# A change to a kernel

A Trainium2 kernel in raw Bass. Each change is traced through the code before it is run; then its result is given, and at the end why.

## The inputs

From the reference program:

~~~python
kernel_name = 'mk_adaln_attn_ffn_d1_seqx_r8_ce6c6a'
~~~

The reference program's inputs, by name, type and shape:

~~~text
x: float32 [32, 32, 512]
itok_B_0_15: int32 [32]
itok_B_78_3631: int32 [32]
L0_cond_weights: float32 [16, 32, 32]
L0_attn_Wq: float32 [512, 4096]
L0_attn_bq: float32 [4096]
L0_attn_Wk: float32 [512, 4096]
L0_attn_bk: float32 [4096]
L0_attn_Wv: float32 [512, 4096]
L0_attn_bv: float32 [4096]
L0_attn_Wo: float32 [4096, 512]
L0_attn_bo: float32 [512]
L0_attn_gq: float32 [4096]
L0_attn_gk: float32 [4096]
L0_cond2_log_dt: float32 [32]
L0_cond2_C: float32 [32, 64, 2]
L0_cond2_log_A_real: float32 [32, 64]
L0_cond2_A_imag: float32 [32, 64]
L0_cond2_D: float32 [32]
L0_ffn_gate: float32 [8, 16]
L0_ffn_kernel: float32 [512, 512]
L0_ffn_bias: float32 [512]
L0_ffn_lora_A: float32 [16, 32, 512]
L0_ffn_lora_B: float32 [16, 512, 32]
L0_ffn_lora_A_shared: float32 [32, 512]
L0_ffn_lora_B_shared: float32 [512, 32]
~~~

## The kernel

This version passes the check below. Parts that the changes do not touch are left out, as marked.

~~~python
import itertools
from contextlib import ExitStack
import concourse.bass as bass
from concourse import mybir
F32 = mybir.dt.float32
F32R = mybir.dt.float32r
I32 = mybir.dt.int32
ALU = mybir.AluOpType
ACT = mybir.ActivationFunctionType
AX_X = mybir.AxisListType.X
P = 128
BATCH, SEQ, FEAT = 32, 32, 512
TOK = BATCH * SEQ
HEADS, HD = 32, 128
INNER = HEADS * HD
KC = FEAT // P
G = TOK // P
MIX_ORDER = (0, 4, 1, 5, 2, 6, 3, 7)
BPG = P // SEQ
HALF = TOK // 2
QUAD = 4
NQ = HEADS // QUAD
NCOND, NLORA, RANK = 16, 16, 32
NSTATE = 64
CL, CA = 32, FEAT // 32
PADL = P + FEAT
# ... lines 27 to 38 left out
def build_program(nc, x, cond_idx, lengths, cond_w, wq, bq, wk, bk, wv, bv, wo, bo, gq, gk,
# ... lines 40 to 42 left out
    with ctx:
        def sb(name, shape, dt=F32, scope=ctx):
            return scope.enter_context(nc.sbuf_tensor(name, shape, dt))
        def sem(name):
            return ctx.enter_context(nc.semaphore(name))
# ... lines 48 to 61 left out
        gqk = sb("gqk", [P, HEADS])
        dqk = sb("dqk", [P, HEADS])
        inv_norm = sb("inv_norm", [P, G, 32])
        var_k = sb("var_k", [P, G, 32])
        var_q = sb("var_q", [P, G])
        row_max = sb("row_max", [P, QUAD * G])
        row_sum = sb("row_sum", [P, QUAD * G])
        row_inv = sb("row_inv", [P, QUAD * G])
# ... lines 70 to 75 stand in the diff
            return params[:, PARAM[name], :]
        def gap(kib):
            return (f"gap{next(gaps)}", [P, int(kib * KIB)], F32)
        gaps = itertools.count()
        (toep1,), (mix_hi, mix_lo) = overlay(
            [("toep1", [P, 16, 512], F32)],
            [("mix_hi", [P, KC, TOK], F32R), ("mix_lo", [P, KC, TOK], F32R)])
# ... lines 83 to 93 left out
        (mix_f,), (acc,) = overlay(
            [("mix_f", [P, KC, TOK], F32)],
            [("acc", [P, G, FEAT], F32)])
        (las_nat, las_t, lbs_nat, lbs_t, kzero), (sm_s, turns, prod), (y_tok, o_stage) = overlay(
            [("las_nat", [P, KC, 32], F32), ("las_t", [P, KC, RANK], F32),
             ("lbs_nat", [P, KC, RANK], F32), ("lbs_t", [P, KC, 32], F32), ("kzero", [32, P], F32)],
            [("sm_s", [P, QUAD, G, 32], F32), ("turns", [P, 16, 32], F32), ("prod", [P, 16, 32], F32)],
            [("y_tok", [P, 2, FEAT], F32), ("o_stage", [P, 2, FEAT], F32)])
# ... lines 102 to 107 stand in the diff
         (ffn_raw,),
         (t_hi, t_lo, w_raw0, w_hi0, w_lo0, w_raw1, w_hi1, w_lo1, qk_sb, sq, sumsq, bo_rows),
         (ffn_lo, ffn_hi, a_all, b_all, ax, fb_rows, mask, _, x2p, y_t, y_hi, y_lo),
# ... lines 111 to 116 stand in the diff
            [gap(16), ("a_turn", [P, G, KC, RANK], F32), ("b_turn", [P, G, KC, 32], F32)],
            [("ffn_raw", [P, KC, FEAT], F32)],
            [("t_hi", [P, KC, TOK], F32R), ("t_lo", [P, KC, TOK], F32R)] +
            [(f"w_{kind}{slot}", [P, n, 2 * HD], dt) for slot in range(2)
             for kind, n, dt in (("raw", 8, F32), ("hi", 7, F32R), ("lo", 7, F32R))] +
            [("qk_sb", [P, 2, 2, TOK], F32), ("sq", [P, 2, TOK], F32), ("sumsq", [P, 2, TOK], F32),
             ("bo_rows", [P, FEAT], F32)],
            [("ffn_lo", [P, KC, FEAT], F32R), ("ffn_hi", [P, KC, FEAT], F32R), ("a_all", [P, KC, G, 2 * RANK], F32),
# ... lines 125 to 134 left out
        def sm(name, lo=0, hi=P):
            return small[lo:hi, SM[name], :]
        x_in = [sem(f"x_in{n}") for n in range(4)]
        cond_in, prm_in, c_in, misc_in = sem("cond_in"), sem("prm_in"), sem("c_in"), sem("misc_in")
        c_dup = sem("c_dup")
        const_ok, sel_const = sem("const_ok"), sem("sel_const")
        condf_ok, hot_ok, mixt_ok = sem("condf_ok"), sem("hot_ok"), sem("mixt_ok")
        zero_ok = sem("zero_ok")
# ... lines 143 to 149 stand in the diff
        p1_mm, p2_mm, p3_mm, p4_mm, p5_mm, p6_mm, p7_mm = (sem(f"p{n}_mm") for n in range(1, 8))
        p1_ok, c11_ok, u2_ok, u3_ok, u4_ok, c12_ok, c22_ok, c21_ok = (
            sem(n) for n in ("p1_ok", "c11_ok", "u2_ok", "u3_ok", "u4_ok", "c12_ok", "c22_ok", "c21_ok"))
        q_sq, k_sq, q_ok, q_sum, k_sum = (sem(n) for n in ("q_sq", "k_sq", "q_ok", "q_sum", "k_sum"))
# ... lines 154 to 163 stand in the diff
        blocks_zero, soft, e_ok, p_ok = sem("blocks_zero"), sem("soft"), sem("e_ok"), sem("p_ok")
        toep_in0, toep_in1, ffn_in, bias_in = (sem(n) for n in ("toep_in0", "toep_in1", "ffn_in", "bias_in"))
        la_in, lb_in, gate_in, las_in, lbs_in = (sem(n) for n in ("la_in", "lb_in", "gate_in", "las_in", "lbs_in"))
        lora_tr, lora, turned, shared_out, lora_out = (sem(n) for n in ("lora_tr", "lora", "turned", "shared_out", "lora_out"))
        a_in, b_in, fhi_ok, flo_ok, yhi_ok, ylo_ok = (sem(n) for n in ("a_in", "b_in", "fhi_ok", "flo_ok", "yhi_ok", "ylo_ok"))
        mask_ok, x2p_ok, xt_mm = sem("mask_ok"), sem("x2p_ok"), sem("xt_mm")
        conv_mm, y_ok, ax_zero, ax_mm, ax_ok = (sem(n) for n in ("conv_mm", "y_ok", "ax_zero", "ax_mm", "ax_ok"))
        bias_ok = sem("bias_ok")
        turn_mm, yt_ok = sem("turn_mm"), sem("yt_ok")
        out_mm, out_ok = sem("out_mm"), sem("out_ok")
        out_dma = [sem("out_dma0"), sem("out_dma1")]
# ... lines 175 to 177 left out
        wv_cols = wv.rearrange("(c p) n -> p c n", p=P)
        wo_rows = wo.rearrange("(h d) n -> d h n", d=HD)
        def every_partition(ap, n, parts=P):
            return bass.AP(ap.tensor, 0, [[0, parts], [1, n]])
        def repeat(ap, axis, n):
            dims = [list(d) for d in ap.ap]
            dims.insert(axis, [0, n])
            return bass.AP(ap.tensor, ap.offset, dims)
# ... lines 186 to 194 left out
        def _(sp):
# ... lines 196 to 214 left out
            sp.wait_ge(tlo_ok, 4)
            sp.dma_start(acc[:], x_rows).then_inc(acc_in, 16)
            sp.wait_ge(lora_tr, 2)
            for c in range(KC):
                sp.dma_start(a_scr[:, c, :, 0:RANK], repeat(las_t[:, c, :], 1, G)).then_inc(shared_out, 16)
            for q in range(4):
                sp.dma_start(bs_scr.rearrange("r (c q o) -> q r c o", q=4, o=32)[q], lbs_t[quadrant(q)]).then_inc(shared_out, 16)
            sp.wait_ge(kzero_ok, 1)
            sp.dma_start(kpad[:, FEAT:], kzero[:, :]).then_inc(kpad_out, 16)
            with sp.Fori(3, HEADS // 2) as i:
# ... lines 225 to 232 stand in the diff
                sp.wait_ge(v_mm, t * G + G)
                load_v(t + 1)
                sp.wait_ge(wo_mm, t * G)
                load_o(t, wo_raw)
# ... lines 237 to 245 stand in the diff
            sp.wait_ge(tab_ok, 1)
            for c in range(KC):
                sp.dma_start(la_nat[quadrant(c)], lora_a[:, :, P * c:P * c + P].rearrange("n r f -> r n f")).then_inc(la_in, 16)
            load_pair(4)
            sp.wait_ge(kern_mm, 1)
            for c in range(KC):
# ... lines 252 to 255 left out
            sp.dma_start(kpad[:, 0:FEAT].rearrange("h (a c) -> a h c", a=CA), k_sb[:]).then_inc(kpad_out, 16)
            sp.wait_ge(v_mm, G * NQ)
            load_o(NQ - 1, wv_raw)
            sp.wait_ge(kpad_out, 32)
            sp.dma_start(toep1[:], bass.AP(kpad.tensor, 16 * PADL, [[1, P], [PADL, 16], [1, 512]])).then_inc(toep_in1, 16)
# ... lines 261 to 274 stand in the diff
            for k in range(2):
                lo = 2 * RANK * k
                sp.dma_start(b_all[lo:lo + RANK], bass.AP(bs_scr.tensor, 0, [[FEAT, RANK], [0, G // 2], [1, FEAT]])).then_inc(b_in, 16)
                sp.dma_start(b_all[lo + RANK:lo + 2 * RANK], b_scr.rearrange("r (j k) o -> k r j o", k=2)[k]).then_inc(b_in, 16)
            sp.wait_ge(wo_mm, G * NQ)
            sp.dma_start(fb_rows[:], every_partition(ffn_b, FEAT)).then_inc(bias_in, 16)
            for g in range(G):
                sp.wait_ge(out_ok, g + 1)
                sp.dma_start(out_rows[g], o_stage[:, g % 2, :]).then_inc(out_dma[g % 2], 16)
            for n in range(2):
                sp.wait_ge(out_dma[n], 16 * G // 2)
# ... lines 286 to 291 stand in the diff
            pool.wait_ge(sel_const, 1)
            gp.memset(ident[:], 0.0).then_inc(const_ok, 1)
            pool.wait_ge(const_ok, 1)
            gp.affine_select(out=ident[:], in_=ident[:], compare_op=ALU.not_equal, fill=1.0, base=0,
                             pattern=[[-1, P]], channel_multiplier=1).then_inc(const_ok, 1)
            def combine(h, slot, count, early=False):
                def part(name):
                    return w_raw[slot][:, W[name] + 1, :]
                if early:
                    done, base = ws_start, h * 4
                else:
                    done, base = ws_ok, h * 4 - 8
                    pool.wait_ge(wlo_ok, h - 1)
                pool.wait_ge(w_in[slot], count)
                gp.tensor_tensor(part("s1"), part("k1"), part("k2"), ALU.add).then_inc(done, 1)
                gp.tensor_tensor(part("s3"), part("q1"), part("k1"), ALU.subtract).then_inc(done, 1)
                pool.wait_ge(done, base + 2)
                gp.tensor_tensor(part("s2"), part("s1"), part("q1"), ALU.subtract).then_inc(done, 1)
                pool.wait_ge(done, base + 3)
                gp.tensor_tensor(part("s4"), part("q2"), part("s2"), ALU.subtract).then_inc(done, 1)
            def token_sums(n):
                b11, b12, b21, b22 = (mix_f[:, chunks, HALF * i + P * n:HALF * i + P * n + P]
                                      for chunks in (slice(0, 2), slice(2, 4)) for i in range(2))
                pool.wait_ge(mixf_ok, n + 1)
                pool.wait_ge(mixhi_ok, 2 * n + 2)
                gp.tensor_tensor(b11, b12, b11, ALU.subtract).then_inc(t_ok, 1)
                pool.wait_ge(t_ok, 4 * n + 1)
                gp.tensor_tensor(b12, b22, b12, ALU.subtract).then_inc(t_ok, 1)
                pool.wait_ge(t_ok, 4 * n + 2)
                gp.tensor_tensor(b22, b22, b11, ALU.subtract).then_inc(t_ok, 1)
                pool.wait_ge(t_ok, 4 * n + 3)
                gp.tensor_tensor(b21, b21, b22, ALU.subtract).then_inc(t_ok, 1)
            combine(0, 0, 32, early=True)
            pool.wait_ge(c_in, 16)
            for part in range(2):
                src = prm_nat[:, 9, :].rearrange("h (n two) -> h n two", two=2)[:, :, part]
                gp.tensor_copy(prm_nat[:, 7 + part, :].rearrange("h (d n) -> h d n", d=2),
                               repeat(src, 1, 2)).then_inc(c_dup, 1)
            gp.memset(ones[:], 1.0).then_inc(const_ok, 1)
            combine(1, 1, 32, early=True)
            for n in range(3):
                token_sums(n)
# ... lines 334 to 336 left out
                ins.then_inc(ssm, 1)
                pool.wait_ge(ssm, count[0])
            pool.wait_ge(prm_ok, 1)
# ... lines 340 to 350 stand in the diff
                step(gp.tensor_scalar(k, k, -MAGIC, None, ALU.add))
# ... lines 352 to 357 stand in the diff
                    step(gp.tensor_scalar(poly, poly, coeff, None, ALU.add))
                step(gp.tensor_scalar(k, k, 127.0, None, ALU.add))
                step(gp.tensor_scalar(k.bitcast(I32), k, 8388608.0, None, ALU.mult))
                step(gp.tensor_tensor(x, poly, k, ALU.mult))
            combine(2, 0, 64)
            step(gp.tensor_copy(sm("dt"), sm("log_dt")))
            exp_in_place(sm("dt"), sm("t0"), sm("t1"))
            combine(3, 1, 64)
            step(gp.tensor_copy(sm("ea"), param("log_a")))
            exp_in_place(sm("ea"), sm("t0"), sm("t1"))
            combine(4, 0, 96)
            step(gp.tensor_tensor(sm("t0"), sm("ea"), sm("dt"), ALU.mult))
            step(gp.tensor_scalar(sm("xr"), sm("t0"), -1.0, None, ALU.mult))
            step(gp.tensor_tensor(sm("th"), param("a_im"), sm("dt"), ALU.mult))
# ... lines 372 to 391 stand in the diff
            pool.wait_ge(c21_ok, HEADS)
            gp.memset(p_blocks[:], 0.0).then_inc(blocks_zero, 1)
            pool.wait_ge(p_ok, 1)
# ... lines 395 to 404 left out
            step(gp.tensor_tensor(expo[:], repeat(mult[:, 0:48], 2, 32), repeat(sm("xr"), 1, 48), ALU.mult))
# ... lines 406 to 422 left out
            step(gp.tensor_scalar(sm("t0"), sm("ex"), 1.0, None, ALU.add))
            step(gp.tensor_tensor(sm("t0"), sm("t0"), sm("thx"), ALU.mult))
            step(gp.tensor_tensor(sm("er"), sm("t0"), cos_th, ALU.mult))
            step(gp.tensor_tensor(sm("t1"), sin_half, sin_half, ALU.mult))
            step(gp.tensor_scalar(sm("t1"), sm("t1"), -2.0, None, ALU.mult))
            step(gp.tensor_tensor(sm("er"), sm("er"), sm("t1"), ALU.add))
            step(gp.tensor_tensor(sm("ei"), sm("ex"), sin_th, ALU.mult))
            step(gp.tensor_tensor(sm("t0"), sm("ei"), param("a_im"), ALU.mult))
            step(gp.tensor_tensor(sm("t1"), sm("er"), sm("ea"), ALU.mult))
            step(gp.tensor_tensor(sm("nr"), sm("t0"), sm("t1"), ALU.subtract))
            step(gp.tensor_tensor(sm("t0"), sm("er"), param("a_im"), ALU.mult))
            step(gp.tensor_tensor(sm("t1"), sm("ei"), sm("ea"), ALU.mult))
# ... lines 435 to 439 left out
            step(gp.tensor_tensor(sm("t0"), param("c_re"), sm("nr"), ALU.mult))
            step(gp.tensor_tensor(sm("t1"), param("c_im"), sm("ni"), ALU.mult))
            step(gp.tensor_tensor(sm("cr2"), sm("t0"), sm("t1"), ALU.subtract))
            step(gp.tensor_tensor(sm("t0"), param("c_re"), sm("ni"), ALU.mult))
            step(gp.tensor_tensor(sm("t1"), param("c_im"), sm("nr"), ALU.mult))
# ... lines 445 to 497 left out
        def _(pe):
            mm = nc.tensor.matmul
            def product3(out, terms, close=True):
                last = None
                for n, (lh, ll, rh, rl) in enumerate(terms):
                    mm(out, lh, rh, start=(n == 0), stop=False)
                    mm(out, lh, rl, start=False, stop=False)
                    last = mm(out, ll, rh, start=False, stop=(close and n == len(terms) - 1))
# ... lines 506 to 508 left out
            for n in range(2):
                last = mm(bank(n), onehot[:].rearrange("n q b -> n (q b)"), cond_nat[:, 512 * n:512 * n + 512],
# ... lines 511 to 513 left out
            for n, g in enumerate(MIX_ORDER):
# ... lines 515 to 519 left out
                for c in range(KC):
                    last = mm(bank(2 + n % 6)[:, P * c:P * c + P], x_nat[:, g, P * c:P * c + P],
# ... lines 522 to 527 left out
            for n in range(9):
                last = nc.tensor.transpose(bank(1)[:, 32 * n:32 * n + 32], prm_nat[:, n, :], ident[0:32, 0:32])
# ... lines 530 to 532 left out
            def product(n, block, slot, hi, lo, chunks, tok):
                last = None
                for i, c in enumerate(chunks):
# ... lines 536 to 539 left out
                    last = mm(bank(n), wl, hi[:, c, tok], start=False, stop=(i == 1))
# ... lines 541 to 555 left out
            def head_scores(h, slot):
# ... lines 557 to 560 left out
                for g in range(G):
                    last = mm(bank(6, 1024)[:, P * g:P * g + P], qk_sb[:, slot, 0, P * g:P * g + P],
# ... lines 563 to 607 left out
            def attend(t, first=False):
                pe.wait_ge(p_ok, t + 1)
                pe.wait_ge(v_ok, t * G + G)
                for u in range(8):
# ... lines 612 to 614 left out
                    for g in range(4 * half, 4 * half + 4):
                        last = mm(bank(2 + u % 4)[:, P * (g % 4):P * (g % 4) + P],
                                  v_sb[:, g, HD * h:HD * h + HD], p_blocks[:, h, g, :], start=True, stop=True)
                    last.then_inc(pv_mm, 1)
            def project_group(t, g, free=True, hi=wo_hi, lo=wo_lo):
                if free:
                    pe.wait_ge(acc_ok, t * 8 + (g - 1))
                tok = slice(P * g, P * g + P)
# ... lines 623 to 637 left out
            for n in range(2):
                last = mm(bank(2 + n), ones[:, :], sumsq[:, 1, HALF * n:HALF * n + HALF], start=True, stop=True)
            last.then_inc(vk_mm, 1)
            pe.wait_ge(q_sum, HEADS - 1)
            for g in range(G):
                last = mm(bank(5)[:, g:g + 1], sumsq[:, 0, P * g:P * g + P], ones[:, 0:1], start=True, stop=True)
# ... lines 644 to 654 left out
            def quad(t):
                attend(t)
                pe.wait_ge(wvlo_ok, t + 2)
                for g in range(G):
                    value_group(t + 1, g)
                project(t)
# ... lines 661 to 664 left out
            for h in range(SEQ):
                last = mm(bank(0, 1024)[0:CA, CL * h:CL * h + CL], u_tab[:, :, h], expo[:, 0:CL, h],
# ... lines 667 to 677 left out
            def transpose_x2(g):
# ... lines 679 to 681 left out
                for c in range(KC):
                    last = nc.tensor.transpose(bank(2 + g % 4)[:, P * c:P * c + P], acc[:, g, P * c:P * c + P],
# ... lines 684 to 694 left out
            def convolve(u):
# ... lines 696 to 702 left out
                for c in range(KC):
                    for q in range(BPG):
                        ch = 4 * u + q
                        last = mm(bank(2 + u % 2)[quadrant(q), P * c:FEAT], x2p[:, ch, c, :],
# ... lines 707 to 709 left out
            def turn(u):
# ... lines 711 to 714 left out
                for c in range(KC):
                    last = nc.tensor.transpose(bank(4 + u % 2)[:, P * c:P * c + P], y_tok[:, u % 2, P * c:P * c + P],
# ... lines 717 to 724 left out
            def down(j):
                if j >= 2:
                    pe.wait_ge(ax_ok, 2 * (j - 1))
                for c in range(KC):
                    last = mm(bank(4 + j % 2, 256), a_all[:, c, 2 * j:2 * j + 2, :].rearrange("p g r -> p (g r)"),
# ... lines 730 to 751 left out
        def _(act):
            sc = nc.scalar
# ... lines 754 to 775 left out
            def mix_out(n):
                tok = slice(P * MIX_ORDER[n], P * MIX_ORDER[n] + P)
# ... lines 778 to 781 left out
                sc.activation(mix_hi[:, :, tok], src, ACT.Copy).then_inc(mixhi_ok, 1)
# ... lines 783 to 789 left out
            sc.activation(params[:].rearrange("p n h -> p (n h)"), bank(1, 288), ACT.Copy).then_inc(prm_ok, 1)
            def bias(name, h):
                return params[:, PARAM[name], bass.ds(here(h), 1)]
            def halves(n):
# ... lines 794 to 800 stand in the diff
                dst = scores[:].rearrange("p h g k -> p (h g k)")[:, bass.ds(here(h) * (G * 32), G * 32)]
                for b in range(BPG):
                    src = bank(6, 1024)[quadrant(b), :].rearrange("p (g k) -> p g k", g=G)[:, :, quadrant(b)]
                    last = sc.activation(dst[quadrant(b), :].rearrange("p (g k) -> p g k", g=G), src, ACT.Copy)
                last.then_inc(s_ok, 1)
            def square_k(h, slot):
                act.wait_ge(c21_ok, h + 1)
                if isinstance(h, int) and h == 0:
                    out = sumsq[:, 1, :]
                else:
                    out = sq[:, 1, :]
                    if not (isinstance(h, int) and h == 1):
                        act.wait_ge(k_sum, h - 1)
                sc.activation(out, qk_sb[:, slot, 1, :], ACT.Square).then_inc(k_sq, 1)
# ... lines 815 to 826 left out
            def head(h, slot, last_head=False):
                first = isinstance(h, int) and h == 0
                if not (isinstance(h, int) and h < 2):
                    extract(h - 2)
                act.wait_ge(p1_mm, h + 1)
                sc.activation(qk_sb[:, slot, 1, halves(0)], bank(0), ACT.Identity, bias=bias("bk", h)).then_inc(p1_ok, 1)
                if first:
                    for n in range(4):
                        t_hi_out(n)
                else:
                    square_k(h - 1, 1 - slot)
                if last_head:
                    split_v0()
                else:
                    split_next(h, slot)
                act.wait_ge(c11_ok, h + 1)
                act.wait_ge(c12_ok, h + 1)
                if first:
                    sc.activation(sumsq[:, 0, :], qk_sb[:, slot, 0, :], ACT.Square).then_inc(q_sq, 1)
                else:
                    if not (isinstance(h, int) and h < 2):
# ... lines 848 to 857 stand in the diff
                for j in range(2):
# ... lines 859 to 866 stand in the diff
            def exp_scores(t):
                act.wait_ge(soft, t * 6 + 3)
                sc.activation(sm_s[:], sm_s[:], ACT.Exp).then_inc(e_ok, 1)
            def attn_out(t, units=range(8)):
                for u in units:
                    h, half = u % QUAD, u // QUAD
                    act.wait_ge(pv_mm, t * 8 + (u + 1))
                    at = here(t * QUAD + h)
                    sc.activation(attn_hi[:, h, HALF * half:HALF * half + HALF], bank(2 + u % 4), ACT.Identity,
                                  bias=params[:, PARAM["bv"], bass.ds(at, 1)]).then_inc(ahi_ok, 1)
            def split_o(t, hi=wo_hi, raw=wo_raw):
                act.wait_ge(wo_in, t * 16 + 16)
# ... lines 879 to 919 stand in the diff
            act.wait_ge(kern_mm, 1)
            act.wait_ge(soft, 6 * 4 + 1)
            sc.activation(k_sb[:].rearrange("a h c -> a (h c)"), bank(0, 1024)[0:CA, :], ACT.Copy).then_inc(kern_ok, 1)
            with act.Fori(4, NQ - 2) as t:
                quad(t)
                split_v(t + 2)
            quad(NQ - 2)
# ... lines 927 to 929 left out
            def x2_out(g):
                act.wait_ge(xt_mm, g + 1)
                sc.activation(x2p[:, :, :, BPG * g:BPG * g + BPG].rearrange("p s c b -> p c b s"),
                              bank(2 + g % 4).rearrange("p (c b s) -> p c b s", c=KC, b=BPG), ACT.Copy).then_inc(x2p_ok, 1)
# ... lines 934 to 938 left out
            for u in range(8):
                act.wait_ge(turn_mm, u + 1)
                part = slice(4 * u, 4 * u + 4)
# ... lines 942 to 945 left out
        def _(dve):
# ... lines 947 to 953 left out
            def split_lo(h, slot):
                dve.wait_ge(whi_ok, h + 1)
                v.tensor_tensor(w_lo[slot][:].rearrange("p b n -> p (b n)"),
                                w_raw[slot][:, 1:8, :].rearrange("p b n -> p (b n)"),
                                w_hi[slot][:].rearrange("p b n -> p (b n)").bitcast(F32), ALU.subtract).then_inc(wlo_ok, 1)
# ... lines 959 to 962 left out
            for b in range(BPG):
                last = v.tensor_copy(mix_w[quadrant(b), :, quadrant(b)],
                                     mix_t[quadrant(b)].rearrange("p d (g b) -> p g d b", b=BPG)[:, :, :, b])
            last.then_inc(mixw_ok, 1)
            def mix_out(n):
                tok = slice(P * MIX_ORDER[n], P * MIX_ORDER[n] + P)
                src = bank(2 + n % 6).rearrange("p (c t) -> p c t", c=KC)
                dve.wait_ge(mixhi_ok, n + 1)
                v.tensor_tensor(mix_lo[:, :, tok], src, mix_hi[:, :, tok].bitcast(F32), ALU.subtract).then_inc(mixlo_ok, 1)
                if n % 2 == 0:
                    v.tensor_copy(mix_f[:, :, tok], src).then_inc(mixf_ok, 1)
            for n in range(4):
                mix_out(n)
            split_lo(0, 0)
            for n in range(4, G):
                mix_out(n)
# ... lines 979 to 985 stand in the diff
            def post(n, h, slot):
                q1, q2 = (qk_sb[:, slot, 0, halves(i)] for i in range(2))
                k1, k2 = (qk_sb[:, slot, 1, halves(i)] for i in range(2))
                if n == "c11":
                    dve.wait_ge(p1_ok, h + 1)
                    dve.wait_ge(p2_mm, h + 1)
                    v.scalar_tensor_tensor(q1, bank(5), dqk[:, bass.ds(h, 1)], k1, ALU.add, ALU.add).then_inc(c11_ok, 1)
                elif n == "u2":
                    dve.wait_ge(c11_ok, h + 1)
                    dve.wait_ge(p6_mm, h + 1)
                    v.tensor_tensor(k1, bank(1), k1, ALU.add).then_inc(u2_ok, 1)
                elif n == "u4":
                    dve.wait_ge(u2_ok, h + 1)
                    dve.wait_ge(p5_mm, h + 1)
                    v.tensor_tensor(k2, bank(2), k1, ALU.add).then_inc(u4_ok, 1)
                elif n == "c12":
                    dve.wait_ge(u4_ok, h + 1)
                    dve.wait_ge(p3_mm, h + 1)
                    v.scalar_tensor_tensor(q2, bank(3), dqk[:, bass.ds(h, 1)], k2, ALU.add, ALU.add).then_inc(c12_ok, 1)
                elif n == "c22":
                    dve.wait_ge(c12_ok, h + 1)
                    dve.wait_ge(p7_mm, h + 1)
                    v.tensor_tensor(k2, bank(4), k2, ALU.add).then_inc(c22_ok, 1)
                elif n == "u3":
                    dve.wait_ge(u4_ok, h + 1)
                    v.tensor_tensor(k1, bank(4), k1, ALU.add).then_inc(u3_ok, 1)
                else:
                    dve.wait_ge(u3_ok, h + 1)
                    dve.wait_ge(p4_mm, h + 1)
                    v.tensor_tensor(k1, bank(1), k1, ALU.add).then_inc(c21_ok, 1)
            def add_squares(m, h, done, total):
                dve.wait_ge(done, h + 1)
# ... lines 1018 to 1053 stand in the diff
            dve.wait_ge(lbs_in, 16)
            v.transpose(lbs_t[:], lbs_nat[:]).then_inc(lora_tr, 1)
            with dve.Fori(1, HEADS // 2 - 1) as i:
                for j in range(2):
                    head(i * 2 + j, j)
            head(HEADS - 2, 0)
            head(HEADS - 1, 1, last_head=True)
# ... lines 1061 to 1064 left out
            for b in range(BPG):
                src = bank(2, 1024)[quadrant(b), :].rearrange("p (g k) -> p g k", g=G)[:, :, quadrant(b)]
                v.tensor_scalar(var_k[quadrant(b)], src, 1.0 / INNER, RMS_EPS, ALU.mult, ALU.add).then_inc(var_ok, 1)
            dve.wait_ge(vq_mm, 1)
            v.tensor_scalar(var_q[:], bank(5, G), 1.0 / INNER, RMS_EPS, ALU.mult, ALU.add).then_inc(var_ok, 1)
# ... lines 1070 to 1086 left out
            def soft_max(t):
# ... lines 1088 to 1091 left out
                dve.wait_ge(soft, t * 6 + 1)
                v.tensor_reduce(row_max[:], flat(sm_s), AX_X, ALU.max).then_inc(soft, 1)
                dve.wait_ge(soft, t * 6 + 2)
                v.tensor_tensor(flat(sm_s), flat(sm_s), repeat(row_max[:], 2, 32), ALU.subtract).then_inc(soft, 1)
            def soft_norm(t):
                dve.wait_ge(e_ok, t + 1)
                v.tensor_reduce(row_sum[:], flat(sm_s), AX_X, ALU.add).then_inc(soft, 1)
                dve.wait_ge(soft, t * 6 + 4)
                v.reciprocal(row_inv[:], row_sum[:]).then_inc(soft, 1)
                dve.wait_ge(soft, t * 6 + 5)
                v.tensor_tensor(flat(sm_s), flat(sm_s), repeat(row_inv[:], 2, 32), ALU.mult).then_inc(soft, 1)
                dve.wait_ge(soft, t * 6 + 6)
                dve.wait_ge(pv_mm, t * 8) if not isinstance(t, int) or t > 0 else None
                for b in range(BPG):
                    last = v.transpose(p_blocks[quadrant(b), :, :, quadrant(b)].rearrange("p h g q -> p (h g) q"),
                                       sm_s[quadrant(b)].rearrange("p h g k -> p (h g) k"))
                last.then_inc(p_ok, 1)
# ... lines 1109 to 1114 stand in the diff
                    tok = slice(HALF * half, HALF * half + HALF)
                    dve.wait_ge(ahi_ok, t * 8 + (u + 1))
                    v.scalar_tensor_tensor(attn_lo[:, h, tok], bank(2 + u % 4),
                                           params[:, PARAM["bv"], bass.ds(t * QUAD + h, 1)],
                                           attn_hi[:, h, tok].bitcast(F32), ALU.add, ALU.subtract).then_inc(alo_ok, 1)
            def split_o(t, hi=wo_hi, lo=wo_lo, raw=wo_raw):
                dve.wait_ge(wohi_ok, t + 1)
                v.tensor_tensor(lo[:].rearrange("p h n -> p (h n)"), raw[:].rearrange("p h n -> p (h n)"),
                                hi[:].rearrange("p h n -> p (h n)").bitcast(F32), ALU.subtract).then_inc(wolo_ok, 1)
            def accumulate(t, groups, first=False):
                for g in groups:
                    dve.wait_ge(wo_mm, t * 8 + (g + 1))
                    if not first:
# ... lines 1128 to 1137 stand in the diff
                accumulate(t, (0, 1, 2), first)
                for c in range(KC):
                    if split:
# ... lines 1141 to 1147 stand in the diff
            quad(NQ - 2, split=False)
            attn_out(NQ - 1, range(4))
            split_o(NQ - 1, hi=wv_hi, lo=wv_lo, raw=wv_raw)
            attn_out(NQ - 1, range(4, 8))
# ... lines 1152 to 1156 left out
            v.tensor_tensor(ffn_lo[:].rearrange("p c n -> p (c n)"), ffn_raw[:].rearrange("p c n -> p (c n)"),
                            ffn_hi[:].rearrange("p c n -> p (c n)").bitcast(F32), ALU.subtract).then_inc(flo_ok, 1)
            dve.wait_ge(mask_ok, 2)
            def y_low(u):
                dve.wait_ge(yt_ok, u + 1)
                part = slice(4 * u, 4 * u + 4)
                v.tensor_tensor(y_lo[:, :, :, part], bank(4 + u % 2).rearrange("p (c s b) -> p c b s", c=KC, s=4),
                                y_hi[:, :, :, part].bitcast(F32), ALU.subtract).then_inc(ylo_ok, 1)
# ... lines 1165 to 1197 left out
def kernel(**inputs):
# ... lines 1199 to 1203 left out
    for name, key, shape, dt in _INS:
        arrays[f"in_{name}"] = np.ascontiguousarray(inputs[key]).reshape(shape)
        args[name] = nc.dram_tensor(f"in_{name}", shape, dt, kind="ExternalInput").ap()
    for name, shape in (("a_scr", (P, KC, G, 2 * RANK)), ("b_scr", (RANK, G, FEAT)), ("bs_scr", (RANK, FEAT))):
        args[name] = nc.dram_tensor(f"{name}_dram", shape, F32, kind="Internal").ap()
    args["kpad"] = nc.dram_tensor("kpad_dram", (SEQ, PADL), F32, kind="Internal").ap()
    args["out"] = nc.dram_tensor("out_dram", (TOK, FEAT), F32, kind="ExternalOutput").ap()
# ... lines 1211 to 1213 left out
~~~

## The check

Each version is built for the chip and then run in the instruction-level simulator with its race detector on. The run must end, and the outputs must be finite and agree with the reference within bounds. A version can fail by a data race, a semaphore race, a deadlock, NaN or inf, wrong values, a read of memory that it has not written, or a refusal by the build. The simulator fills memory that was never written with NaN and refuses most reads of bytes that still belong to an earlier tile.

## Change 1, to the kernel above

~~~diff
--- before.py
+++ after.py
@@ -70,6 +70,7 @@
         len_col = sb("len_col", [P, 1])
         len_row_i = sb("len_row_i", [P, 1], I32)
         d_rows = sb("d_rows", [CA, 32])
+        probe = sb("probe", [P, 1])
         gate_b = sb("gate_b", [P, G, NLORA])
         PARAM = dict(bq=0, bk=1, gq=2, gk=3, bv=4, log_a=5, a_im=6, c_re=7, c_im=8)
         def param(name):
@@ -102,6 +103,7 @@
         u_tab = prod
         ((_, x_nat),
          (wo_raw, _, wv_raw),
+         (_, wv_raw1),
          (_, ang, expo, mult, quarter, quarter_pi),
          (_, la_nat, lb_nat),
          (_, a_turn, b_turn),
@@ -111,6 +113,7 @@
          (wo_lo, wo_hi, _, wv_lo, wv_hi, v_sb, p_blocks, attn_hi, attn_lo)) = overlay(
             [gap(76), ("x_nat", [P, G, FEAT], F32)],
             [("wo_raw", [P, QUAD, FEAT], F32), gap(24), ("wv_raw", [P, KC, 512], F32)],
+            [gap(8), ("wv_raw1", [P, KC, 512], F32)],
             [gap(16), ("ang", [P, 67, 32], F32), ("expo", [P, 48, 32], F32), ("mult", [P, 67], F32),
              ("quarter", [P, 67], F32), ("quarter_pi", [P, 67], F32)],
             [gap(16), ("la_nat", [P, NLORA, P], F32), ("lb_nat", [P, KC, NLORA, RANK], F32)],
@@ -143,7 +146,7 @@
         prm_mm, prm_ok = sem("prm_mm"), sem("prm_ok")
         mixw_mm, mixw_ok = sem("mixw_mm"), sem("mixw_ok")
         mix_mm, mixhi_ok, mixlo_ok, mixf_ok = (sem(n) for n in ("mix_mm", "mixhi_ok", "mixlo_ok", "mixf_ok"))
-        t_ok, thi_ok, tlo_ok = sem("t_ok"), sem("thi_ok"), sem("tlo_ok")
+        t_ok, t3_ok, thi_ok, tlo_ok = sem("t_ok"), sem("t3_ok"), sem("thi_ok"), sem("tlo_ok")
         gqk_ok = sem("gqk_ok")
         w_in = [sem("w_in0"), sem("w_in1")]
         ws_start, ws_ok, whi_ok, wlo_ok = (sem(n) for n in ("ws_start", "ws_ok", "whi_ok", "wlo_ok"))
@@ -154,10 +157,11 @@
         s_mm, s_ok = sem("s_mm"), sem("s_ok")
         ssm, ang_ok, fn_ok, tab_ok = (sem(n) for n in ("ssm", "ang_ok", "fn_ok", "tab_ok"))
         kern_mm, kern_ok, kern_d, kpad_out = sem("kern_mm"), sem("kern_ok"), sem("kern_d"), sem("kpad_out")
-        kzero_ok, d_zero = sem("kzero_ok"), sem("d_zero")
+        kzero_ok, d_zero, probe_ok = sem("kzero_ok"), sem("d_zero"), sem("probe_ok")
+        probe_done = sem("probe_done")
         vk_mm, vq_mm, var_ok, std_ok, norm = (sem(n) for n in ("vk_mm", "vq_mm", "var_ok", "std_ok", "norm"))
         bo_in, acc_in, acc_set = sem("bo_in"), sem("acc_in"), sem("acc_set")
-        wv_in, wo_in = sem("wv_in"), sem("wo_in")
+        wv_in, wv1_in, wo_in = sem("wv_in"), sem("wv1_in"), sem("wo_in")
         wvhi_ok, wvlo_ok, wohi_ok, wolo_ok = sem("wvhi_ok"), sem("wvlo_ok"), sem("wohi_ok"), sem("wolo_ok")
         v_mm, v_ok, pv_mm, ahi_ok, alo_ok = (sem(n) for n in ("v_mm", "v_ok", "pv_mm", "ahi_ok", "alo_ok"))
         wo_mm, acc_ok = sem("wo_mm"), sem("acc_ok")
@@ -225,8 +229,8 @@
                 for j in range(2):
                     sp.wait_ge(wlo_ok, i * 2 + (j - 1))
                     load_qk(i * 2 + j, j)
-            def load_v(t):
-                sp.dma_start(wv_raw[:], wv_cols[:, :, bass.ds(t * 512, 512)]).then_inc(wv_in, 16)
+            def load_v(t, tile=wv_raw, done=wv_in):
+                sp.dma_start(tile[:], wv_cols[:, :, bass.ds(t * 512, 512)]).then_inc(done, 16)
             def load_o(t, tile):
                 sp.dma_start(tile[:], wo_rows[:, bass.ds(t * QUAD, QUAD), :]).then_inc(wo_in, 16)
             def load_pair(t):
@@ -237,9 +241,8 @@
             sp.wait_ge(wlo_ok, HEADS - 1)
             load_v(0)
             sp.wait_ge(p4_mm, HEADS)
+            load_v(1, wv_raw1, wv1_in)
             load_o(0, wo_raw)
-            sp.wait_ge(v_mm, G)
-            load_v(1)
             load_pair(1)
             load_pair(2)
             load_pair(3)
@@ -261,14 +264,14 @@
             sp.wait_ge(wo_mm, G * (NQ - 1))
             sp.dma_start(ffn_raw[:], ffn_w.rearrange("(c p) n -> p c n", p=P)).then_inc(ffn_in, 16)
             sp.wait_ge(turned, 2)
+            sp.wait_ge(soft, 6 * (NQ - 1) + 1)
+            sp.dma_start(toep0[:], bass.AP(kpad.tensor, 0, [[1, P], [PADL, 16], [1, 512]])).then_inc(toep_in0, 16)
             for c in range(KC):
                 for q in range(4):
                     sp.dma_start(a_scr[quadrant(q), c, :, RANK:], a_turn[quadrant(c), :, q, :]).then_inc(lora_out, 16)
             for q in range(4):
                 sp.dma_start(b_scr.rearrange("r g (c q o) -> q r (g c) o", q=4, o=32)[q],
                              b_turn[quadrant(q)].rearrange("r g c o -> r (g c) o")).then_inc(lora_out, 16)
-            sp.wait_ge(soft, 6 * (NQ - 1) + 1)
-            sp.dma_start(toep0[:], bass.AP(kpad.tensor, 0, [[1, P], [PADL, 16], [1, 512]])).then_inc(toep_in0, 16)
             sp.wait_ge(shared_out, 16 * 8)
             sp.wait_ge(lora_out, 16 * 20)
             sp.dma_start(a_all[:].rearrange("p c g r -> p (c g r)"), a_scr.rearrange("p c g r -> p (c g r)")).then_inc(a_in, 16)
@@ -286,6 +289,7 @@
         @block.gpsimd
         def _(pool):
             gp = nc.gpsimd
+            gp.memset(probe[:], 1.0).then_inc(probe_ok, 1)
             gp.memset(d_rows[:], 0.0).then_inc(d_zero, 1)
             gp.iota(cond_no[:], [[0, 1]], base=0, channel_multiplier=1,
                     allow_small_or_imprecise_dtypes=True).then_inc(sel_const, 1)
@@ -340,11 +344,13 @@
             gp.tensor_tensor(dqk[:], param("bq"), param("bk"), ALU.subtract).then_inc(gqk_ok, 1)
             step(gp.tensor_tensor(gqk[:], param("gq"), param("gk"), ALU.mult))
             gp.tensor_scalar(gqk[:], gqk[:], 2.0, None, ALU.mult).then_inc(gqk_ok, 1)
-            token_sums(3)
             pool.wait_ge(misc_in, 48)
             step(gp.tensor_copy(len_col[:], len_row_i[:]))
             gp.memset(kzero[:], 0.0).then_inc(kzero_ok, 1)
             def exp_in_place(x, k, poly):
+                exp_reduce(x, k, poly)
+                exp_series(x, k, poly)
+            def exp_reduce(x, k, poly):
                 step(gp.tensor_scalar(x, x, 88.0, -87.0, ALU.min, ALU.max))
                 step(gp.tensor_scalar(k, x, 1.4426950408889634, None, ALU.mult))
                 step(gp.tensor_scalar(k, k, MAGIC, None, ALU.add))
@@ -352,6 +358,7 @@
                 for part in (LN2_HI, LN2_LO):
                     step(gp.tensor_scalar(poly, k, -part, None, ALU.mult))
                     step(gp.tensor_tensor(x, x, poly, ALU.add))
+            def exp_series(x, k, poly):
                 step(gp.tensor_scalar(poly, x, EXP_COEFFS[0], EXP_COEFFS[1], ALU.mult, ALU.add))
                 for coeff in EXP_COEFFS[2:]:
                     step(gp.tensor_tensor(poly, poly, x, ALU.mult))
@@ -372,20 +379,22 @@
             step(gp.tensor_tensor(sm("t0"), sm("ea"), sm("ea"), ALU.mult))
             step(gp.tensor_tensor(sm("t1"), param("a_im"), param("a_im"), ALU.mult))
             step(gp.tensor_tensor(sm("den"), sm("t0"), sm("t1"), ALU.add))
+            combine(5, 1, 96)
             step(gp.memset(sm("t2"), -1.0))
             step(gp.tensor_tensor(sm("rden"), sm("den"), sm("t2"), ALU.pow))
+            combine(6, 0, 128)
             step(gp.tensor_copy(sm("ex"), sm("xr")))
-            combine(5, 1, 96)
-            exp_in_place(sm("ex"), sm("t0"), sm("t1"))
-            combine(6, 0, 128)
+            exp_reduce(sm("ex"), sm("t0"), sm("t1"))
+            combine(7, 1, 128)
+            exp_series(sm("ex"), sm("t0"), sm("t1"))
+            combine(8, 0, 160)
             pool.wait_ge(bo_in, 16)
             pool.wait_ge(acc_in, 16)
-            for n in range(2):
-                gp.tensor_tensor(acc[:, 4 * n:4 * n + 4, :], acc[:, 4 * n:4 * n + 4, :], repeat(bo_rows[:], 1, 4),
-                                 ALU.add).then_inc(acc_set, 1)
-                combine(7 + n, 1 - n, 128 + 32 * n)
-            combine(9, 1, 160)
-            with pool.Fori(5, HEADS // 2) as i:
+            for g in range(G):
+                gp.tensor_tensor(acc[:, g, :], acc[:, g, :], bo_rows[:], ALU.add).then_inc(acc_set, 1)
+                combine(9 + g, (g + 1) % 2, 32 * ((9 + g) // 2) + 32)
+            combine(17, 1, 288)
+            with pool.Fori(9, HEADS // 2) as i:
                 for j in range(2):
                     combine(i * 2 + j, j, i * 32 + 32)
             pool.wait_ge(p4_mm, HEADS)
@@ -794,7 +803,8 @@
                 return slice(HALF * n, HALF * n + HALF)
             def t_hi_out(n):
                 chunks, tok = ((slice(0, 2), 0), (slice(0, 2), 1), (slice(2, 4), 1), (slice(2, 4), 0))[n]
-                act.wait_ge(t_ok, 13 + n)
+                act.wait_ge(t_ok, 9 + n)
+                act.wait_ge(t3_ok, n + 1)
                 sc.activation(t_hi[:, chunks, halves(tok)], mix_f[:, chunks, halves(tok)], ACT.Copy).then_inc(thi_ok, 1)
             def extract(h):
                 act.wait_ge(s_mm, h + 1)
@@ -848,10 +858,11 @@
                         act.wait_ge(q_sum, h - 1)
                     sc.activation(sq[:, 0, :], qk_sb[:, slot, 0, :], ACT.Square).then_inc(q_sq, 1)
                 act.wait_ge(q_sq, h + 1)
+                if first:
+                    act.wait_ge(gqk_ok, 2)
                 at = here(h)
                 sc.activation(qk_sb[:, slot, 0, :], qk_sb[:, slot, 0, :], ACT.Copy,
                               scale=gqk[:, bass.ds(at, 1)]).then_inc(q_ok, 1)
-            act.wait_ge(gqk_ok, 2)
             head(0, 0)
             head(1, 1)
             with act.Fori(1, HEADS // 2 - 1) as i:
@@ -859,8 +870,8 @@
                     head(i * 2 + j, j)
             head(HEADS - 2, 0)
             head(HEADS - 1, 1, last_head=True)
+            extract(HEADS - 2)
             square_k(HEADS - 1, 1)
-            extract(HEADS - 2)
             def value_out(t, g):
                 act.wait_ge(v_mm, t * G + (g + 1))
                 sc.activation(v_sb[:, g, :], bank(g % 2), ACT.Copy).then_inc(v_ok, 1)
@@ -879,41 +890,48 @@
                 sc.activation(hi[:].rearrange("p h n -> p (h n)"), raw[:].rearrange("p h n -> p (h n)"),
                               ACT.Copy).then_inc(wohi_ok, 1)
             def split_v(t):
-                act.wait_ge(wv_in, t * 16 + 16)
+                act.wait_ge(wv_in, t * 16)
                 act.wait_ge(v_mm, t * G)
                 sc.activation(wv_hi[:].rearrange("p c n -> p (c n)"), wv_raw[:].rearrange("p c n -> p (c n)"),
                               ACT.Copy).then_inc(wvhi_ok, 1)
             value_out(0, 0)
             extract(HEADS - 1)
-            value_out(0, 1)
+            act.wait_ge(probe_ok, 1)
+            sc.activation(probe[:], probe[:], ACT.Sqrt).then_inc(probe_done, 1)
             act.wait_ge(norm, 1)
             sc.activation(var_k[:], inv_norm[:], ACT.Sqrt).then_inc(std_ok, 1)
-            for g in range(2, 6):
+            act.wait_ge(probe_done, 1)
+            sc.activation(probe[:], probe[:], ACT.Exp).then_inc(probe_done, 1)
+            for g in range(1, 4):
                 value_out(0, g)
             exp_scores(0)
-            for g in range(6, G):
+            for g in range(4, G):
                 value_out(0, g)
-            def quad(t, tables=False, first=False):
-                attn_out(t, range(4))
-                if first:
-                    split_v(1)
-                attn_out(t, range(4, 8))
+            act.wait_ge(wv1_in, 16)
+            act.wait_ge(v_mm, G)
+            sc.activation(wv_hi[:].rearrange("p c n -> p (c n)"), wv_raw1[:].rearrange("p c n -> p (c n)"),
+                          ACT.Copy).then_inc(wvhi_ok, 1)
+            def tables():
+                act.wait_ge(ang_ok, 1)
+                sc.activation(sm("thx"), sm("xr"), ACT.Tanh, scale=0.5).then_inc(fn_ok, 1)
+                sc.activation(ang[:], ang[:], ACT.Sin).then_inc(fn_ok, 1)
+                sc.activation(expo[:], expo[:], ACT.Exp).then_inc(fn_ok, 1)
+            def quad(t):
+                attn_out(t)
+                if isinstance(t, int) and t == 0:
+                    act.wait_ge(wvlo_ok, 2)
                 split_o(t)
                 for g in range(5):
                     value_out(t + 1, g)
-                if tables:
-                    act.wait_ge(ang_ok, 1)
-                    sc.activation(sm("thx"), sm("xr"), ACT.Tanh, scale=0.5).then_inc(fn_ok, 1)
-                    sc.activation(ang[:], ang[:], ACT.Sin).then_inc(fn_ok, 1)
-                    sc.activation(expo[:], expo[:], ACT.Exp).then_inc(fn_ok, 1)
                 exp_scores(t + 1)
                 for g in range(5, G):
                     value_out(t + 1, g)
-            quad(0, first=True)
+            quad(0)
             split_v(2)
             quad(1)
             split_v(3)
-            quad(2, tables=True)
+            quad(2)
+            tables()
             split_v(4)
             quad(3)
             split_v(5)
@@ -979,7 +997,17 @@
             def halves(n):
                 return slice(HALF * n, HALF * n + HALF)
             CH1, CH2 = slice(0, 2), slice(2, 4)
-            for n, (chunks, tok) in enumerate(((CH1, 0), (CH1, 1), (CH2, 1), (CH2, 0))):
+            b11, b12, b21, b22 = (mix_f[:, chunks, HALF * n + 3 * P:HALF * n + HALF] for chunks in (CH1, CH2) for n in range(2))
+            dve.wait_ge(mixf_ok, 4)
+            dve.wait_ge(mixhi_ok, G)
+            v.tensor_tensor(b11, b12, b11, ALU.subtract).then_inc(t3_ok, 1)
+            dve.wait_ge(t3_ok, 1)
+            v.tensor_tensor(b12, b22, b12, ALU.subtract).then_inc(t3_ok, 1)
+            v.tensor_tensor(b22, b22, b11, ALU.subtract).then_inc(t3_ok, 1)
+            dve.wait_ge(t3_ok, 3)
+            v.tensor_tensor(b21, b21, b22, ALU.subtract).then_inc(t3_ok, 1)
+            def t_low(n):
+                chunks, tok = ((CH1, 0), (CH1, 1), (CH2, 1), (CH2, 0))[n]
                 dve.wait_ge(thi_ok, n + 1)
                 v.tensor_tensor(t_lo[:, chunks, halves(tok)], mix_f[:, chunks, halves(tok)],
                                 t_hi[:, chunks, halves(tok)].bitcast(F32), ALU.subtract).then_inc(tlo_ok, 1)
@@ -1018,36 +1046,39 @@
                 if not (isinstance(h, int) and h == 1):
                     dve.wait_ge(total, h - 1)
                 v.tensor_tensor(sumsq[:, m, :], sumsq[:, m, :], sq[:, m, :], ALU.add).then_inc(total, 1)
-            def split_v(t, parts=(0, 1, 2, 3)):
+            def split_v(t, parts=(0, 1, 2, 3), raw=wv_raw):
                 if 0 in parts:
                     dve.wait_ge(wvhi_ok, t + 1)
                 for c in parts:
-                    last = v.tensor_tensor(wv_lo[:, c, :], wv_raw[:, c, :], wv_hi[:, c, :].bitcast(F32), ALU.subtract)
+                    last = v.tensor_tensor(wv_lo[:, c, :], raw[:, c, :], wv_hi[:, c, :].bitcast(F32), ALU.subtract)
                 if KC - 1 in parts:
                     last.then_inc(wvlo_ok, 1)
             def head(h, slot, last_head=False):
-                first = isinstance(h, int) and h == 0
-                if not first:
-                    post("c21", h - 1, 1 - slot)
-                    if not (isinstance(h, int) and h == 1):
-                        add_squares(0, h - 1, q_sq, q_sum)
+                post("c21", h - 1, 1 - slot)
+                if not (isinstance(h, int) and h == 1):
+                    add_squares(0, h - 1, q_sq, q_sum)
                 post("c11", h, slot)
                 post("u2", h, slot)
                 post("u4", h, slot)
-                if not first:
-                    if not (isinstance(h, int) and h == 1):
-                        add_squares(1, h - 1, k_sq, k_sum)
+                if not (isinstance(h, int) and h == 1):
+                    add_squares(1, h - 1, k_sq, k_sum)
                 post("c12", h, slot)
                 if last_head:
                     split_v(0)
                 else:
-                    if not first:
-                        dve.wait_ge(p4_mm, h)
+                    dve.wait_ge(p4_mm, h)
                     split_lo(h + 1, 1 - slot)
                 post("c22", h, slot)
                 post("u3", h, slot)
-            dve.wait_ge(gqk_ok, 2)
-            head(0, 0)
+            for n in range(3):
+                t_low(n)
+            dve.wait_ge(gqk_ok, 1)
+            post("c11", 0, 0)
+            t_low(3)
+            post("u2", 0, 0)
+            split_lo(1, 1)
+            for part in ("u4", "c12", "c22", "u3"):
+                post(part, 0, 0)
             head(1, 1)
             dve.wait_ge(las_in, 16 * 4)
             v.transpose(las_t[:], las_nat[:]).then_inc(lora_tr, 1)
@@ -1109,6 +1140,7 @@
             soft_max(0)
             dve.wait_ge(blocks_zero, 1)
             soft_norm(0)
+            split_v(1, raw=wv_raw1)
             def attn_out(t, units=range(8)):
                 for u in units:
                     h, half = u % QUAD, u // QUAD
@@ -1128,10 +1160,7 @@
                         dve.wait_ge(acc_ok, t * 8 + (g - 7))
                     v.tensor_tensor(acc[:, g, :], bank(6 + g % 2), acc[:, g, :], ALU.add).then_inc(acc_ok, 1)
             def quad(t, first=False, split=True):
-                attn_out(t, range(4))
-                if first:
-                    split_v(1)
-                attn_out(t, range(4, 8))
+                attn_out(t)
                 split_o(t)
                 soft_max(t + 1)
                 soft_norm(t + 1)
@@ -1141,7 +1170,7 @@
                         split_v(t + 2, (c,))
                     accumulate(t, (3 + c,), first)
                 accumulate(t, (7,), first)
-            dve.wait_ge(acc_set, 2)
+            dve.wait_ge(acc_set, G)
             quad(0, first=True)
             with dve.Fori(1, NQ - 2) as t:
                 quad(t)
~~~

### Trace

1. The hunks in order:
- New `probe` [P,1].
- New overlay view `wv_raw1` at 8 KiB, 8 KiB long.
- New semaphores `t3_ok`, `probe_ok`, `probe_done`, `wv1_in`.
- SP: `load_v(1, wv_raw1, wv1_in)` goes out after `p4_mm`; `toep0` is loaded before the LoRA scratch stores.
- Pool: `probe` memset added, `token_sums(3)` removed, `exp_in_place` split, combines moved, `acc` bias added per group.
- ACT: `t_hi_out` waits on `t_ok` 9+n and `t3_ok` n+1; the `gqk_ok` wait moves; `extract`/`square_k` swap; probe activations, value order, `split_v`, `tables` change.
- DVE: the last token quarter's four sums move here on `t3_ok`; `t_low` interleaves with head 0; `split_v(1)` reads `wv_raw1`; `acc_set` threshold becomes G.

2. `wv_raw1`: does it land on live bytes? `t_hi` fills 0 to 16 KiB of the overlay, so 8 to 16 KiB is its chunks 2 and 3. The load follows `sp.wait_ge(p4_mm, HEADS)`, which also guards `load_o(0, wo_raw)` over chunks 0 and 1. c21, the last post, needs p4, and the Trainium skill's TensorE page says matmuls complete in program order. `wo_hi` probably covers 8 to 16 KiB too (its row is left out); ACT adds `act.wait_ge(wvlo_ok, 2)` before `split_o(0)`, so the split finishes reading first. Closed on printed lines.

3. Counts of `wv_in`: load 0 gives 16, load 1 goes to `wv1_in`, load 2 gives 32. `split_v(2)` waits 2*16 = 32, and `split_v(7)` waits 112, with loads 0,2,...,7 giving 7*16 = 112. `load_v(2)` waits `v_mm` 16. The block for t=1 waits `wv1_in` 16 and `v_mm` 8 before rewriting `wv_hi`; DVE then waits `wvhi_ok` 2 before rewriting `wv_lo`, so PE's reads for t=0 are over. The counts agree.

4. Could quad(0) deadlock? DVE runs `soft_max(0)`, `soft_norm(0)` (needs `e_ok` 1), then `split_v(1)`. ACT gives `exp_scores(0)`, `value_out(0,4..7)`, then `wvhi_ok` 2. PE needs `p_ok` 1 and `v_ok` 8, then `wvlo_ok` 2. No cycle appears. ACT's `value_out(0,1)` now follows `norm`; whether PE needs `v_ok` 2 before `vk_mm` is in left-out lines.

5. Pool combines: h=5 slot 1 count 96 (heads 1,3,5); h=6 slot 0 count 128; h=7 slot 1 count 128; h=8 slot 0 count 160. In the loop, g=0 is h=9, slot 1, 160; g=4 is h=13, slot 1, 224; g=7 is h=16, slot 0, 288. Then h=17, 288; the Fori starts with h=18, 320. All match the loads. `ws_ok` bases stay in head order. `acc_set` gets 8 increments against G = 8. Scratch t0/t1 is untouched by the combines. SP's loop needs `kzero_ok`, given before `combine(2)`. Clean.

6. Probe: Pool's memset increments `probe_ok`, ACT waits 1, Sqrt increments `probe_done`, Exp waits 1. The values are 1 and e; written before read.

7. `tables` after quad(2): the rest of ACT's quad(2) needs soft and value work, not the tables. `kern_mm` is waited on only after quad(3). The exact PE position is left out. The `toep0` load keeps its `soft` wait, now ahead of the scratch stores, after `turned`.

8. DVE `t_low(3)` after c11: c11 needs p1 and p2. In this scheme the T4 piece feeds p4, whose result is used only in c21 of head 0, inside `head(1, 1)`. `post("u2")` follows `t_low(3)`. No cycle in the printed lines; PE's `tlo_ok` thresholds are left out. `gqk_ok` 1 is enough for `dqk`, the first incrementer on Pool.

9. ACT's moved wait: does anything still order the params write before `bias("bk", 0)`? `sc.activation(params...).then_inc(prm_ok, 1)` is followed in head(0) by `act.wait_ge(p1_mm, 1)` and the bias read. Formerly `gqk_ok` 2 came through Pool's `prm_ok` wait. Now the order rests on PE having waited for `prm_ok` before p1, in left-out lines. p1 writes bank 0, not bank 1 where the params sat, so that wait is not implied. The VectorE page warns that a same-engine read after write needs a wait and reports a stale ScalarE operand. Left open, a second exposure.

10. The moved sums, columns 3*128 to 512 of each half. First op: b11 = b12 - b11, `t3_ok` 1, then `dve.wait_ge(t3_ok, 1)`. Second: b12 = b22 - b12, `t3_ok` 2. Third, immediately: b22 = b22 - b11, `t3_ok` 3. Then a wait for 3 and the fourth op.
RAW: the third reads b11, ordered by the wait for 1; the fourth reads b22, ordered by the wait for 3. Sound.
WAR: the second reads b22 and the third overwrites the same b22 bytes with only the threshold 1 behind it. Can anything else order them? `mixf_ok` and `mixhi_ok` precede both; no other wait lies between.

11. Is queue order enough for that overlap? Pool's version of the same pair has `pool.wait_ge(t_ok, 4 * n + 2)` precisely there. On DVE, c11 reads k1 and u2 overwrites it after `dve.wait_ge(c11_ok, h + 1)`; u4 reads k1 and u3 overwrites it after `u4_ok`; c12 reads k2 and c22 overwrites it after `c12_ok`. ACT waits `q_sq` before scaling in place what Square read. Every printed same-engine overwrite after a read carries a completion wait, and so does the second new op, which overwrites b12 only after `t3_ok` 1. The VectorE page says the DRAIN is not a data-visibility fence and that a next op that is not held may start earlier. The second and third ops are therefore unordered on b22 as far as semaphores show. An in-order element stream would probably still give the right numbers, so the symptom is a report of the race rather than bad values.

12. `t_hi_out`: n=0 to 3 wait `t3_ok` 1 to 4 and `t_ok` 9 to 12, matching b11, b12, b22, b21 in both streams. The `acc` load over `mix_f` still waits `tlo_ok` 4. Closed.

13. Weighing: slots, counts and tables hold. The missing ordering on b22 is present on every schedule and comes early, before head 0 can finish; the params read is a possible second race on hidden lines. The forecast is a race reported on `mix_f`, with the remaining doubt being whether the detector treats DVE's queue order as enough for a write after a read.

Verdict before the run: it fails with a data race (chance of passing: 33 in 100).

### Result

The version passed the check. It also gave the right result on a Trainium2 chip.

## Why change 1 passed

A near version failed with a semaphore race:

~~~text
SemaphoreRace: SP (I-121) increments semaphore 176:wv_in from 16 to 32 and is not ordered after Activation (I-3350)'s wait for it >= 16, which can be met by SP (I-119) (incremented it to 16) and also by this update: on hardware the wait may pass after either.
~~~

From that version to this one:

~~~diff
--- before.py
+++ after.py
@@ -162,5 +162,5 @@
         vk_mm, vq_mm, var_ok, std_ok, norm = (sem(n) for n in ("vk_mm", "vq_mm", "var_ok", "std_ok", "norm"))
         bo_in, acc_in, acc_set = sem("bo_in"), sem("acc_in"), sem("acc_set")
-        wv_in, wo_in = sem("wv_in"), sem("wo_in")
+        wv_in, wv1_in, wo_in = sem("wv_in"), sem("wv1_in"), sem("wo_in")
         wvhi_ok, wvlo_ok, wohi_ok, wolo_ok = sem("wvhi_ok"), sem("wvlo_ok"), sem("wohi_ok"), sem("wolo_ok")
         v_mm, v_ok, pv_mm, ahi_ok, alo_ok = (sem(n) for n in ("v_mm", "v_ok", "pv_mm", "ahi_ok", "alo_ok"))
@@ -230,6 +230,6 @@
                     sp.wait_ge(wlo_ok, i * 2 + (j - 1))
                     load_qk(i * 2 + j, j)
-            def load_v(t, tile=wv_raw):
-                sp.dma_start(tile[:], wv_cols[:, :, bass.ds(t * 512, 512)]).then_inc(wv_in, 16)
+            def load_v(t, tile=wv_raw, done=wv_in):
+                sp.dma_start(tile[:], wv_cols[:, :, bass.ds(t * 512, 512)]).then_inc(done, 16)
             def load_o(t, tile):
                 sp.dma_start(tile[:], wo_rows[:, bass.ds(t * QUAD, QUAD), :]).then_inc(wo_in, 16)
@@ -242,5 +242,5 @@
             load_v(0)
             sp.wait_ge(p4_mm, HEADS)
-            load_v(1, wv_raw1)
+            load_v(1, wv_raw1, wv1_in)
             load_o(0, wo_raw)
             load_pair(1)
@@ -891,5 +891,5 @@
                               ACT.Copy).then_inc(wohi_ok, 1)
             def split_v(t):
-                act.wait_ge(wv_in, t * 16 + 16)
+                act.wait_ge(wv_in, t * 16)
                 act.wait_ge(v_mm, t * G)
                 sc.activation(wv_hi[:].rearrange("p c n -> p (c n)"), wv_raw[:].rearrange("p c n -> p (c n)"),
@@ -908,5 +908,5 @@
             for g in range(4, G):
                 value_out(0, g)
-            act.wait_ge(wv_in, 32)
+            act.wait_ge(wv1_in, 16)
             act.wait_ge(v_mm, G)
             sc.activation(wv_hi[:].rearrange("p c n -> p (c n)"), wv_raw1[:].rearrange("p c n -> p (c n)"),
~~~

The fragile place is the early load of the second value block. The base issued `load_v(1)` after `sp.wait_ge(v_mm, G)`, so by then Activation had passed its wait for block 0. Change 1 removes that wait and issues the load after `sp.wait_ge(p4_mm, HEADS)`, which shows neither that the first `wv_in` wait has passed nor that the first load has landed.

The near version kept `wv_in` for both loads. Its message names SP I-121 raising `wv_in` from 16 to 32 and Activation's wait for >= 16, which either load can meet. The waiting instruction is likely the one in `split_v0()`. The rule comes from the message. The DMA page of the Trainium skill gives the chip-side reason: engine completions of two DMAs in flight can mix on a shared semaphore, so 16 would not prove that block 0 landed. No chip run of the near version is shown.

Here `load_v(1, wv_raw1, wv1_in)` counts on its own semaphore, met by `act.wait_ge(wv1_in, 16)`. Block 2 becomes the second `wv_in` load, hence `act.wait_ge(wv_in, t * 16)`, 32 at t = 2. It is issued only after `v_mm` 16, which follows block 1's split and so Activation's earlier wait. The bytes of `wv_raw1` are probably what `act.wait_ge(wvlo_ok, 2)` keeps from the output-weight split; the row that places `wo_hi` is left out.

The trace in hindsight. Step 11's forecast of a report went wrong. Step 10 observed correctly that the second new DVE op reads `b22` and that `v.tensor_tensor(b22, b22, b11, ALU.subtract)` overwrites it with no wait for the second op; step 11 called that a race. The pair is a write after a read on one engine. The VectorE page's measured hazard is a same-engine read after write, and the TensorE page calls the Vector queue strict FIFO; neither says how the checker judges a write after a read. The waits at 1 and 3 cover both reads after writes. Printed waits between other such pairs were taken as a sign that this one would be reported. The pass shows only that no report came for this pair, whose third op itself reads the same `b22` that it overwrites.

Step 13's forecast of a race reported on `mix_f` falls with it; the ordering on `b22` is still missing. Step 9's params read was left as a possible second race; no race was reported there in the passing version, and the printed lines do not show the ordering.

Step 2 called the `wv_raw1` bytes closed on printed lines, though the row that places `wo_hi` is left out. Step 3's counts are right, but it never asked why the load needed `wv1_in`: the removed `sp.wait_ge(v_mm, G)` had separated the two increments.

To carry over. When a DMA load is moved ahead of the wait that kept it behind an earlier load's consumer, check whether both still increment one semaphore and recount later thresholds. On one DVE queue, do not take the silence on this one write after a read as leave to drop the waits that the other printed pairs carry.
